# A change to a kernel

A Trainium2 kernel in Tile for eight cores. Each change is traced through the code before it is run; then its result is given, and at the end why.

## The inputs

From the reference program:

~~~python
kernel_name = 'mk_flamingo_gated_d1_seqx_r8_b3f39c'
~~~

The reference program's inputs, by name, type and shape, before any split over the cores:

~~~text
x: bfloat16 [16, 128, 256]
ctx_2048: bfloat16 [16, 128, 256]
g_xattn: bfloat16 [1]
g_ffn: bfloat16 [1]
L0_xattn_ssm_kernel: bfloat16 [16, 256]
L0_xattn_D: bfloat16 [16]
L0_ffn_w_router: bfloat16 [256, 32]
L0_ffn_corr_bias: bfloat16 [32]
L0_ffn_gate_w: bfloat16 [32, 256, 176]
L0_ffn_up_w: bfloat16 [32, 256, 176]
L0_ffn_down_w: bfloat16 [32, 176, 256]
L0_ffn_sh_gate_w: bfloat16 [256, 352]
L0_ffn_sh_up_w: bfloat16 [256, 352]
L0_ffn_sh_down_w: bfloat16 [352, 256]
~~~

## The kernel

This version passes the check below. Lines that stand in the diff are not repeated here, as marked.

~~~python
import numpy as np
import concourse.bass as bass
from concourse import mybir
from concourse.kernels.custom_comms.operand import get_peer_info
from concourse.libnrt import PhysicalAddress, logical_to_physical_core_id
dt = mybir.dt
ALU = mybir.AluOpType
ACT = mybir.ActivationFunctionType
AX = mybir.AxisListType
ET = mybir.EngineType
F32, F32R, BF16, F16, I32 = dt.float32, dt.float32r, dt.bfloat16, dt.float16, dt.int32
E, M, H = 32, 176, 256
EPS = 1e-5
SKIP = 64
ALLC = ("core_a", "core_b", "hbm")
def input_shard_spec():
    return {
        "x": (None, ALLC, None),
        "ctx_2048": (None, ALLC, None),
        "L0_xattn_ssm_kernel": (ALLC, None),
        "L0_xattn_D": (ALLC,),
# ... lines 22 to 38 stand in the diff
    out = outs[0]
# ... lines 40 to 46 stand in the diff
        tc.sbuf_pool(name="work", bufs=1) as sp,
        tc.sbuf_pool(name="ring", bufs=4) as rp,
        tc.psum_pool(name="big", bufs=4) as pg,
        tc.psum_pool(name="small", bufs=2) as pt,
        tc.psum_pool(name="accs", bufs=1) as pa,
    ):
        kpad = cp.tile([2, 384], BF16, name="kpad")
        nc.vector.memset(kpad[:], 0.0)
        warm = cp.tile([128, 512], BF16, name="warm")
        nc.vector.memset(warm[:], 0.0)
        epsc = cp.tile([128, 1], F32, name="epsc")
        nc.vector.memset(epsc[:], EPS)
        c1 = cp.tile([128, 256], BF16, name="c1")
        c2 = cp.tile([128, E + 2], BF16, name="c2")
        xs = sp.tile([128, 2, 256], BF16, name="xs")
        xr = sp.tile([128, 2, 256], BF16, name="xr")
# ... lines 63 to 84 stand in the diff
        nc.sync.dma_start(out=shg[:], in_=ins["L0_ffn_sh_gate_w"].rearrange("(p k) m -> p k m", k=2))
        nc.sync.dma_start(out=shu[:], in_=ins["L0_ffn_sh_up_w"].rearrange("(p k) m -> p k m", k=2))
        for b, (o, w) in enumerate(((0, 112), (112, 128), (240, 112))):
            nc.sync.dma_start(out=shd[0:w, b], in_=ins["L0_ffn_sh_down_w"][o:o + w])
        def warmup(n):
            for _ in range(n):
                w_ = pg.tile([128, 512], F32, name="gu")
# ... lines 92 to 98 stand in the diff
            tp = pt.tile([128, 2, 2, 128], dtype, name="tp")
            for c in range(2):
                for r in range(2):
                    nc.tensor.transpose(tp[:, c, r], src[:, r, 128 * c:128 * c + 128], ident)
# ... lines 103 to 109 stand in the diff
            nc.vector.bn_stats(st[:], xs[:, r])
# ... lines 111 to 120 stand in the diff
        def head_cols(t, c, h):
            return t[:, c].rearrange("s (b h i) -> s b h i", h=2, i=8)[:, :, h]
        def make_kv(eng, h, c):
            k3 = head_cols(kt, c, h)
            eng.tensor_tensor(
                kvs[h][c][:].rearrange("p (i b j) -> p i b j", i=8, j=8),
                k3.rearrange("p b i -> p i b").unsqueeze(3).broadcast_to([128, 8, 16, 8]),
                k3.unsqueeze(1).broadcast_to([128, 8, 16, 8]),
                ALU.mult,
# ... lines 130 to 135 stand in the diff
        def make_toep(h):
            tt = pt.tile([128, 256], F32, name="tp")
            nc.tensor.matmul(tt[:], flip, hank[:, h], start=True, stop=True)
# ... lines 139 to 146 stand in the diff
                sl = slice(512 * n, 512 * n + 512)
                y = pg.tile([128, 512], F32, name="gu")
                for s in range(t + 1):
                    o = 128 * (t - s)
                    nc.tensor.matmul(y[:], toep[:, h, o:o + 128], kvs[h][s][:, sl], start=(s == 0), stop=(s == t))
                ys[h, t, n] = y
        def times_q(h, t, n, via_pool=False):
            if (h, t) not in ps:
                ps[h, t] = sp.tile([128, 1024], F32R, name=f"p{h}{t}")
            y, p = ys[h, t, n], ps[h, t]
            q3 = head_cols(qt, t, h).rearrange("p b i -> p i b")[:, 4 * n:4 * n + 4]
            eng = nc.vector
            if via_pool:
                yc = sp.tile([128, 512], F32, name=f"yc{h}{t}{n}")
                nc.scalar.copy(yc[:], y[:])
                y, eng = yc, nc.gpsimd
            eng.tensor_tensor(
                p[:, 512 * n:512 * n + 512].rearrange("p (i b j) -> p i b j", i=4, j=8),
                y[:].rearrange("p (i b j) -> p i b j", i=4, j=8),
                q3.unsqueeze(3).broadcast_to([128, 4, 16, 8]),
                ALU.mult,
            )
        x1p = [pa.tile([128, 256], F32, name=f"x1p{h}") for h in range(2)]
        def sum_heads(h, t, n):
            for i in range(4 * n, 4 * n + 4):
                nc.tensor.matmul(x1p[h][:, 128 * t:128 * t + 128], ps[h, t][:, 128 * i:128 * i + 128], idr[:], start=False, stop=(i == 7 and t == 1))
# ... lines 173 to 221 stand in the diff
            nc.vector.bn_aggr(mv2[h][:], st[:])
            nc.scalar.activation(sd2[:, h:h + 1], mv2[h][:, 1:2], ACT.Sqrt, bias=epsc[:])
        def norm_apply(h):
            nc.vector.reciprocal(rs2[:, h:h + 1], sd2[:, h:h + 1])
            nc.vector.tensor_scalar(xn[:, h], x1p[h][:], mv2[h][:, 0:1], rs2[:, h:h + 1], ALU.subtract, ALU.mult)
        def norm_transpose(h):
            tp = pt.tile([128, 2, 128], F16, name="tp")
            for k in range(2):
                nc.tensor.transpose(tp[:, k], sub(xn[:], h * 256 + k, [[2, 128]]), idh[:])
            return tp
        lg = pt.tile([128, 2, E], F32, name="tp")
        def logits(h):
# ... lines 234 to 247 stand in the diff
        norm_stats(1)
        nc.scalar.activation(dum[:], sd2[:, 1:2], ACT.Silu)
        norm_apply(1)
# ... lines 251 to 425 stand in the diff
                    return PhysicalAddress.from_phys(logical_to_physical_core_id(chip + r))
                def mask(r):
                    return get_peer_info(peer(r), peer(0)).peer_dma_mask
# ... lines 429 to 440 stand in the diff
~~~

## The check

Each version is built for the chip and then run in the instruction-level simulator with its race detector on. The run must end, and the outputs must be finite and agree with the reference within bounds. A version can fail by a data race, a semaphore race, a deadlock, NaN or inf, wrong values, a read of memory that it has not written, or a refusal by the build. The simulator fills memory that was never written with NaN and refuses most reads of bytes that still belong to an earlier tile. Tile gives a tile its slot at its first write; tiles of one tag take their slots in the order in which the code first writes them, while other ready work may be reordered; a deadlock over slots is found when the kernel is built.

## Change 1, to the kernel above

~~~diff
--- before.py
+++ after.py
@@ -22,17 +22,19 @@
     }
 def sub(ap, offset, dims):
     return bass.AP(ap.tensor, ap.offset + offset, [list(ap.ap[0])] + [list(d) for d in dims])
+NSPEC, NSURE = 2, 4
 def constants():
     import ml_dtypes
     eye = np.eye(128, dtype=np.float32)
-    desc = np.broadcast_to(SKIP - np.arange(E, dtype=np.float32), (128, E))
-    col = (SKIP - np.arange(128, dtype=np.float32))[:, None]
     first = np.concatenate([eye, eye[:, ::-1]], axis=1)
-    second = np.concatenate([desc, np.concatenate([col, col], axis=1)], axis=1)
+    asc = np.broadcast_to(1 + np.arange(E, dtype=np.float32), (128, E))
+    col = np.arange(128, dtype=np.float32)[:, None]
+    second = np.concatenate([asc, col, 1 + col], axis=1)
     return first.astype(ml_dtypes.bfloat16), second.astype(ml_dtypes.bfloat16)
 def kernel(tc, ins, outs):
     with tc.manual_schedule():
         emit(tc, ins, outs)
+GROUPS = ((1, 2), (3, 4), (5, 6), (7,))
 def emit(tc, ins, outs):
     nc = tc.nc
     x, ctx = ins["x"], ins["ctx_2048"]
@@ -40,7 +42,7 @@
     c1_np, c2_np = constants()
     c1_d = nc.inline_tensor(c1_np, name="consts1")
     c2_d = nc.inline_tensor(c2_np, name="consts2")
-    gats = [nc.dram_tensor(f"gathered{r}", [16, 16, 256], BF16) for r in range(1, 8)]
+    gats = [nc.dram_tensor(f"gathered{g[0]}", [16, 16 * len(g), 256], BF16) for g in GROUPS]
     with (
         tc.sbuf_pool(name="const", bufs=1) as cp,
         tc.sbuf_pool(name="wts", bufs=1) as wp,
@@ -63,22 +65,27 @@
         cs = sp.tile([128, 2, 256], BF16, name="cs")
         nc.scalar.dma_start(out=c1[:], in_=c1_d[:, :])
         nc.sync.dma_start(out=cs[:], in_=ctx.rearrange("b (g r) l -> (b g) r l", r=2))
+        nc.sync.dma_start(out=xs[:], in_=x.rearrange("b (g r) l -> (b g) r l", r=2))
         nc.sync.dma_start(out=kpad[:, 127:383], in_=ins["L0_xattn_ssm_kernel"][:, :])
-        nc.sync.dma_start(out=xs[:], in_=x.rearrange("b (g r) l -> (b g) r l", r=2))
         dsk = cp.tile([128, 2], BF16, name="dsk")
         nc.gpsimd.dma_start(out=dsk[:], in_=ins["L0_xattn_D"][:].partition_broadcast(128))
         gx = cp.tile([128, 2], BF16, name="gx")
         nc.gpsimd.dma_start(out=gx[:, 0:1], in_=ins["g_xattn"][:].partition_broadcast(128))
         nc.gpsimd.dma_start(out=gx[:, 1:2], in_=ins["g_ffn"][:].partition_broadcast(128))
+        bias = cp.tile([128, E], BF16, name="bias")
+        nc.gpsimd.dma_start(out=bias[:], in_=ins["L0_ffn_corr_bias"][:].partition_broadcast(128))
         idb, flip = c1[:, 0:128], c1[:, 128:256]
-        desc, col = c2[:, 0:E], c2[:, E:E + 1]
+        asc, col0, col1 = c2[:, 0:E], c2[:, E:E + 1], c2[:, E + 1:E + 2]
         hank = cp.tile([128, 2, 256], BF16, name="hank")
         toep = cp.tile([128, 2, 256], F32R, name="toep")
         for h in range(2):
             src = kpad[h:h + 1, :]
             nc.sync.dma_start(out=hank[:, h], in_=bass.AP(src.tensor, src.offset, [list(src.ap[0]), [1, 128], [1, 256]]))
+        nc.sync.dma_start(out=c2[:], in_=c2_d[:, :])
         for h in range(2):
             nc.sync.dma_start(out=xr[:, h], in_=x[:, 8 * h:8 * h + 8, :])
+        wr = cp.tile([128, 2, E], BF16, name="wr")
+        nc.sync.dma_start(out=wr[:], in_=ins["L0_ffn_w_router"].rearrange("(p k) e -> p k e", k=2))
         shg = wp.tile([128, 2, 352], BF16, name="shg")
         shu = wp.tile([128, 2, 352], BF16, name="shu")
         shd = wp.tile([128, 3, H], BF16, name="shd")
@@ -92,7 +99,7 @@
                 nc.tensor.matmul(w_[:], warm[:, 0:128], warm[:], start=True, stop=True)
         dum = cp.tile([128, 1], F32, name="dum")
         nc.scalar.activation(dum[:], epsc[:], ACT.Sqrt)
-        warmup(7)
+        warmup(4)
         kt = sp.tile([128, 2, 256], BF16, name="kt")
         qt = sp.tile([128, 2, 256], F32, name="qt")
         def transposed(dst, src, dtype, ident):
@@ -103,7 +110,7 @@
             for c in range(2):
                 nc.scalar.copy(dst[:, c].rearrange("s (p r) -> s r p", r=2), tp[:, c])
         transposed(kt, cs, BF16, idb)
-        warmup(3)
+        warmup(4)
         mv = sp.tile([128, 2, 2], F32, name="mv")
         for r in range(2):
             st = sp.tile([128, 6], F32, name=f"st{r}")
@@ -111,10 +118,6 @@
             nc.vector.bn_aggr(mv[:, r], st[:])
         sd = sp.tile([128, 2], F32, name="sd")
         nc.scalar.activation(sd[:].unsqueeze(2), mv[:, :, 1:2], ACT.Sqrt, bias=epsc[:])
-        rs = sp.tile([128, 2], F32, name="rs")
-        nc.vector.reciprocal(rs[:], sd[:])
-        nm = sp.tile([128, 2], F32, name="nm")
-        nc.vector.scalar_tensor_tensor(nm[:].unsqueeze(2), mv[:, :, 0:1], -1.0, rs[:].unsqueeze(2), ALU.mult, ALU.mult)
         idf = cp.tile([128, 128], F32, name="idf")
         nc.gpsimd.tensor_copy(idf[:], idb)
         kvs = [[sp.tile([128, 1024], F32R, name=f"kv{h}{c}") for c in range(2)] for h in range(2)]
@@ -130,6 +133,10 @@
             )
         make_kv(nc.vector, 0, 0)
         make_kv(nc.gpsimd, 0, 1)
+        rs = sp.tile([128, 2], F32, name="rs")
+        nc.vector.reciprocal(rs[:], sd[:])
+        nm = sp.tile([128, 2], F32, name="nm")
+        nc.vector.scalar_tensor_tensor(nm[:].unsqueeze(2), mv[:, :, 0:1], -1.0, rs[:].unsqueeze(2), ALU.mult, ALU.mult)
         q = sp.tile([128, 2, 256], F32, name="q")
         for r in range(2):
             nc.scalar.activation(q[:, r], xs[:, r], ACT.Identity, bias=nm[:, r:r + 1], scale=rs[:, r:r + 1])
@@ -139,8 +146,7 @@
             nc.vector.scalar_tensor_tensor(toep[:, h, 0:128], idb, dsk[:, h:h + 1], tt[:, 0:128], ALU.mult, ALU.add)
             nc.scalar.copy(toep[:, h, 128:256], tt[:, 128:256])
         make_toep(0)
-        warmup(2)
-        transposed(qt, q, F32, idf[:])
+        make_kv(nc.vector, 1, 0)
         ys, ps = {}, {}
         def conv(h, t):
             for n in range(2):
@@ -173,49 +179,43 @@
         def residual(h):
             nc.tensor.matmul(x1p[h][:], idb, xr[:, h], start=True, stop=False)
         conv(0, 0)
+        transposed(qt, q, F32, idf[:])
+        conv(0, 1)
         times_q(0, 0, 0)
         times_q(0, 0, 1)
         make_toep(1)
-        make_kv(nc.vector, 1, 0)
-        conv(0, 1)
+        ns = 2 * NSPEC
+        bias2 = cp.tile([128, E], F32, name="bias2")
+        nc.gpsimd.tensor_scalar(bias2[:], bias[:], 2.0, None, ALU.mult)
+        bm = sp.tile([128, 8], F32, name="bm")
+        bi = sp.tile([128, 8], dt.uint32, name="bi")
+        nc.vector.max(bm[:], bias2[:])
+        nc.vector.max_index(bi[:], bm[:], bias2[:])
         tg = cp.tile([128, 2], F32, name="tg")
         nc.scalar.activation(tg[:], gx[:], ACT.Tanh)
         idr = cp.tile([128, 128], F32R, name="idr")
         nc.gpsimd.tensor_scalar(idr[:], idb, tg[:, 0:1], None, ALU.mult)
-        nc.scalar.activation(dum[:], epsc[:], ACT.Sqrt)
         make_kv(nc.gpsimd, 1, 1)
+        conv(1, 0)
+        residual(0)
+        residual(1)
         times_q(0, 1, 0)
         times_q(0, 1, 1)
-        residual(0)
         sum_heads(0, 0, 0)
         sum_heads(0, 0, 1)
-        conv(1, 0)
+        times_q(1, 0, 0)
+        times_q(1, 0, 1, via_pool=True)
+        nc.scalar.activation(dum[:], epsc[:], ACT.Sqrt)
+        conv(1, 1)
         sum_heads(0, 1, 0)
         sum_heads(0, 1, 1)
-        bias = cp.tile([128, E], BF16, name="bias")
-        wr = cp.tile([128, 2, E], BF16, name="wr")
-        nc.gpsimd.dma_start(out=wr[:], in_=ins["L0_ffn_w_router"].rearrange("(p k) e -> p k e", k=2))
-        nc.gpsimd.dma_start(out=bias[:], in_=ins["L0_ffn_corr_bias"][:].partition_broadcast(128))
-        nc.gpsimd.dma_start(out=c2[:], in_=c2_d[:, :])
-        times_q(1, 0, 0)
-        times_q(1, 0, 1, via_pool=True)
-        idh = cp.tile([128, 128], F16, name="idh")
-        nc.gpsimd.tensor_copy(idh[:], idb)
-        onem = cp.tile([128, 128], BF16, name="onem")
-        nc.gpsimd.memset(onem[:], 1.0)
-        comb = sp.tile([128, 2, 128], BF16, name="comb")
-        nc.gpsimd.memset(comb[:], 0.0)
-        bias2 = cp.tile([128, E], F32, name="bias2")
-        nc.gpsimd.tensor_scalar(bias2[:], bias[:], 2.0, None, ALU.mult)
-        colf = cp.tile([128, 1], F32, name="colf")
-        nc.gpsimd.tensor_copy(colf[:], col)
-        conv(1, 1)
-        x1s = sp.tile([128, 2, 256], F32, name="x1s")
         xn = sp.tile([128, 2, 256], F16, name="xn")
         xnt = sp.tile([128, 2, 256], F16, name="xnt")
         sd2 = sp.tile([128, 2], F32, name="sd2")
         rs2 = sp.tile([128, 2], F32, name="rs2")
         mv2 = [sp.tile([128, 2], F32, name=f"mv2{h}") for h in range(2)]
+        idh = cp.tile([128, 128], F16, name="idh")
+        nc.gpsimd.tensor_copy(idh[:], idb)
         def norm_stats(h):
             st = sp.tile([128, 6], F32, name=f"st2{h}")
             nc.vector.bn_stats(st[:], x1p[h][:])
@@ -234,14 +234,13 @@
             for k in range(2):
                 nc.tensor.matmul(lg[:, h], xnt[:, k, 128 * h:128 * h + 128], wr[:, k], start=(k == 0), stop=(k == 1))
         times_q(1, 1, 0)
+        times_q(1, 1, 1)
         norm_stats(0)
-        times_q(1, 1, 1)
-        residual(1)
         sum_heads(1, 0, 0)
+        sum_heads(1, 0, 1)
         sum_heads(1, 1, 0)
-        sum_heads(1, 0, 1)
+        sum_heads(1, 1, 1)
         norm_apply(0)
-        sum_heads(1, 1, 1)
         tp0 = norm_transpose(0)
         nc.scalar.copy(xnt[:, :, 0:128], tp0[:])
         logits(0)
@@ -251,175 +250,239 @@
         tp1 = norm_transpose(1)
         nc.vector.tensor_copy(xnt[:, :, 128:256], tp1[:])
         logits(1)
-        th = sp.tile([128, 2, E], F32, name="th")
-        nc.scalar.activation(th[:], lg[:], ACT.Tanh, scale=0.5)
-        sc = sp.tile([128, 2, E], F32, name="sc")
-        nc.gpsimd.tensor_scalar(sc[:], th[:], 0.5, 0.5, ALU.mult, ALU.add)
-        for h in range(2):
-            nc.scalar.copy(x1s[:, h], x1p[h][:])
-        acc = [pa.tile([128, 256], F32, name=f"x1p{h}") for h in range(2)]
-        def gate_up(w, lhs):
-            gu = pg.tile([128, 512], F32, name="gu")
-            for f, g in ((0, 0), (256, 1)):
-                for k in range(2):
-                    nc.tensor.matmul(gu[0:w, f:f + 256], lhs(g, k), xnt[:, k], start=(k == 0), stop=(k == 1))
-            sil = rp.tile([128, 256], BF16, name="sil")
-            nc.scalar.activation(sil[0:w], gu[0:w, 0:256], ACT.Silu)
-            return gu, sil
-        def down_mm(a, w, rows, first, last):
-            for h in range(2):
-                nc.tensor.matmul(acc[h][:], a[0:w, 128 * h:128 * h + 128], rows, start=first, stop=last)
-        pending = []
-        for b, (o, w) in enumerate(((0, 112), (112, 128), (240, 112))):
-            gu, sil = gate_up(w, lambda g, k: (shg, shu)[g][:, k, o:o + w])
-            up = rp.tile([128, 256], BF16, name="up")
-            nc.scalar.copy(up[0:w], gu[0:w, 256:512])
-            a = sp.tile([128, 256], BF16, name=f"sha{b}")
-            nc.gpsimd.tensor_tensor(a[0:w], up[0:w], sil[0:w], ALU.mult)
-            pending.append((a, w, shd[0:w, b]))
-        closing = pending.pop()
-        sfc = sp.tile([128, 2, E], F32, name="sfc")
-        nc.vector.tensor_tensor(sfc[:], th[:], bias2[:].unsqueeze(1).broadcast_to([128, 2, E]), ALU.add)
-        s4 = sfc[:].rearrange("p h (g f) -> p (h g) f", f=4)
-        pr = sp.tile([128, 16, 6], F32, name="pr")
-        nc.vector.tensor_tensor(pr[:, :, 0:3], s4[:, :, 0:3], s4[:, :, 1:4], ALU.add)
-        nc.vector.tensor_tensor(pr[:, :, 3:5], s4[:, :, 0:2], s4[:, :, 2:4], ALU.add)
-        nc.vector.tensor_tensor(pr[:, :, 5:6], s4[:, :, 0:1], s4[:, :, 3:4], ALU.add)
-        gs = sp.tile([128, 16], F32, name="gs")
-        nc.vector.tensor_reduce(gs[:], pr[:], AX.X, ALU.max)
-        m8 = sp.tile([128, 2, 8], F32, name="m8")
-        for h in range(2):
-            nc.vector.max(m8[:, h], gs[:, 8 * h:8 * h + 8])
-        low = sp.tile([128, 16], F32, name="low")
-        nc.vector.tensor_tensor(low[:].rearrange("p (h g) -> p h g", h=2), gs[:].rearrange("p (h g) -> p h g", h=2), m8[:, :, 3:4].broadcast_to([128, 2, 8]), ALU.is_lt)
-        mk = sp.tile([128, 2, E], F32, name="mk")
-        nc.vector.scalar_tensor_tensor(mk[:].rearrange("p h (g f) -> p (h g) f", f=4), low[:].unsqueeze(2).broadcast_to([128, 16, 4]), -1e30, s4, ALU.mult, ALU.add)
-        m6 = sp.tile([128, 2, 8], F32, name="m6")
-        for h in range(2):
-            nc.vector.max(m6[:, h], mk[:, h])
-        for h in range(2):
-            nc.vector.scalar_tensor_tensor(comb[:, h, 0:E], mk[:, h], m6[:, h, 5:6], sc[:, h], ALU.is_ge, ALU.mult)
-        oc = pt.tile([128, E], F32, name="tp")
-        for h in range(2):
-            nc.tensor.matmul(oc[:], onem[:], comb[:, h, 0:E], start=(h == 0), stop=(h == 1))
-        combT = sp.tile([128, 256], BF16, name="combT")
-        tpc = pt.tile([128, 2, 128], BF16, name="tp")
-        for h in range(2):
-            nc.tensor.transpose(tpc[:, h], comb[:, h], idb)
-        nc.scalar.copy(combT[:].rearrange("p (h t) -> p h t", h=2), tpc[:])
-        key = sp.tile([128, 4, E], F32, name="key")
-        val = sp.tile([128, E], F32, name="val")
-        sel = sp.tile([128, E], BF16, name="sel")
-        offs = sp.tile([1, E], I32, name="offs")
-        fill = sp.tile([1, E], F32, name="fill")
-        cnt = sp.tile([1, E], F32, name="cnt")
-        num = sp.tile([1, 1], F32, name="num")
-        numi = sp.tile([1, 1], I32, name="numi")
-        nc.vector.scalar_tensor_tensor(key[:, 0], oc[:], 0.0, desc, ALU.is_gt, ALU.mult)
-        for r in range(4):
-            sl = slice(8 * r, 8 * r + 8)
-            v = val[:, sl]
-            nc.vector.max(v, key[:, r])
-            v2 = val[0:1, sl].rearrange("p (c s) -> p s c", s=2)
-            f2 = fill[:, sl].rearrange("p (c s) -> p s c", s=2)
-            o2 = offs[:, sl].rearrange("p (c s) -> p s c", s=2)
-            nc.vector.tensor_scalar(o2[:, 0], v2[:, 0], -1.0, float(SKIP), ALU.mult, ALU.add)
-            nc.vector.scalar_tensor_tensor(f2[:, 1], v2[:, 1], 0.0, v2[:, 0], ALU.is_equal, ALU.mult)
-            nc.vector.tensor_tensor(f2[:, 0], f2[:, 1], v2[:, 1], ALU.add)
-            nc.vector.tensor_scalar(o2[:, 1], f2[:, 0], -1.0, float(SKIP), ALU.mult, ALU.add)
-            nc.vector.tensor_scalar(sel[:, sl], v, colf[:], None, ALU.is_equal)
-            if r == 0:
-                nc.vector.tensor_scalar(cnt[:], key[0:1, 0], 0.0, None, ALU.is_gt)
-                nc.vector.tensor_reduce(num[:], cnt[:], AX.X, ALU.add)
-                nc.vector.tensor_copy(numi[:], num[:])
-            if r < 3:
-                nc.vector.match_replace(key[:, r + 1], v, key[:, r], 0.0)
+        bif = sp.tile([128, ns], F32, name="bif")
+        nc.gpsimd.tensor_copy(bif[:], bi[:, 0:ns])
+        colf = cp.tile([128, 2], F32, name="colf")
+        nc.gpsimd.tensor_copy(colf[:], c2[:, E:E + 2])
+        eqs = sp.tile([128, ns], F32, name="eqs")
+        nc.gpsimd.tensor_scalar(eqs[:], bif[:], colf[:, 0:1], None, ALU.is_equal)
+        seen = sp.tile([128, ns], F32, name="seen")
+        nc.gpsimd.tensor_copy(seen[:, 0:1], eqs[:, 0:1])
+        for s in range(1, ns):
+            nc.gpsimd.tensor_tensor(seen[:, s:s + 1], seen[:, s - 1:s], eqs[:, s:s + 1], ALU.add)
+        sels = sp.tile([128, ns], BF16, name="sels")
+        nc.gpsimd.tensor_copy(sels[:, 0:1], eqs[:, 0:1])
+        fresh = sp.tile([128, ns], F32, name="fresh")
+        nc.gpsimd.tensor_scalar(fresh[:, 1:ns], seen[:, 0:ns - 1], 0.0, None, ALU.is_equal)
+        nc.gpsimd.tensor_tensor(sels[:, 1:ns], eqs[:, 1:ns], fresh[:, 1:ns], ALU.mult)
+        taken = cp.tile([128, E], BF16, name="taken")
+        nc.gpsimd.tensor_scalar(taken[:], idb[:, 0:E], seen[:, ns - 1:ns], -256.0 * SKIP, ALU.mult, ALU.mult)
+        onem = cp.tile([128, 128], BF16, name="onem")
+        nc.gpsimd.memset(onem[:], 1.0)
+        comb = sp.tile([128, 2, 128], BF16, name="comb")
+        nc.gpsimd.memset(comb[:], 0.0)
+        htg = cp.tile([128, 1], F32, name="htg")
+        nc.gpsimd.tensor_scalar(htg[:], tg[:, 1:2], 0.5, None, ALU.mult)
         why = "slots past the last used pair hold an index out of bounds on purpose: their load is skipped"
-        gw, uw, dw = [], [], []
-        for c in range(16):
-            g_ = wp.tile([128, 2, 2, M], BF16, name=f"gw{c}")
-            u_ = wp.tile([128, 2, 2, M], BF16, name=f"uw{c}")
-            d_ = wp.tile([128, 3, H], BF16, name=f"dw{c}")
-            gw.append(g_); uw.append(u_); dw.append(d_)
+        def load_pair(name, slots, pool_rows):
+            g_ = wp.tile([128, 2, 2, M], BF16, name=f"gw{name}")
+            u_ = wp.tile([128, 2, 2, M], BF16, name=f"uw{name}")
+            d_ = wp.tile([128, 3, H], BF16, name=f"dw{name}")
             for s in range(2):
-                slot = offs[0:1, 2 * c + s:2 * c + s + 1]
-                o = nc.values_load(slot, engines=(ET.SP,), skip_runtime_bounds_check_because=why)
-                op = nc.values_load(slot, engines=(ET.Pool,), skip_runtime_bounds_check_because=why)
-                def ld(eng, dst, src):
-                    eng.dma_start(out=dst, in_=src, bounds_check="skip_entire_dma")
+                o = nc.values_load(slots[s], engines=(ET.SP,), skip_runtime_bounds_check_because=why)
+                op = nc.values_load(slots[s], engines=(ET.Pool,), skip_runtime_bounds_check_because=why) if pool_rows else None
+                def ld(pool, dst, rows):
+                    eng, v = (nc.gpsimd, op) if pool else (nc.sync, o)
+                    src = ins["L0_ffn_down_w"][bass.ds(v, 1)].rearrange("e m h -> (e m) h")
+                    eng.dma_start(out=dst, in_=src[rows], bounds_check="skip_entire_dma")
                 for t_, nm_ in ((g_, "L0_ffn_gate_w"), (u_, "L0_ffn_up_w")):
-                    ld(nc.sync, t_[:, s].rearrange("p k m -> p (k m)"), ins[nm_][bass.ds(o, 1)].rearrange("e (p k) m -> (e p) (k m)", k=2))
-                rows = lambda v: ins["L0_ffn_down_w"][bass.ds(v, 1)].rearrange("e m h -> (e m) h")
+                    src = ins[nm_][bass.ds(o, 1)].rearrange("e (p k) m -> (e p) (k m)", k=2)
+                    nc.sync.dma_start(out=t_[:, s].rearrange("p k m -> p (k m)"), in_=src, bounds_check="skip_entire_dma")
                 if s == 0:
-                    if c % 2:
-                        ld(nc.sync, d_[0:112, 0], rows(o)[0:112])
-                    else:
-                        ld(nc.gpsimd, d_[0:112, 0], rows(op)[0:112])
-                    ld(nc.gpsimd, d_[0:64, 1], rows(op)[112:176])
+                    ld(pool_rows > 3, d_[0:112, 0], slice(0, 112))
+                    ld(pool_rows > 2, d_[0:64, 1], slice(112, 176))
                 else:
-                    ld(nc.gpsimd, d_[64:128, 1], rows(op)[0:64])
-                    ld(nc.gpsimd, d_[0:112, 2], rows(op)[64:176])
-        def combine_rows(c):
-            cbp = pt.tile([128, 2, 256], F32, name="tp")
-            for s in range(2):
-                g = 2 * c + s
-                nc.tensor.matmul(cbp[:, s], sel[:, g:g + 1].broadcast_to([128, 128]), combT[:], start=True, stop=True)
-            cbs = rp.tile([128, 2, 256], BF16, name="cbs")
-            nc.scalar.copy(cbs[:], cbp[:])
-            return cbs
-        started = [False]
-        def flush(queue, keep):
-            while len(queue) > keep:
-                a, w, rows = queue.pop(0)
-                down_mm(a, w, rows, not started[0], False)
-                started[0] = True
-        def routed(c, queue, cbs, more):
-            raw = (gw[c], uw[c])
-            mid = [rp.tile([128, 2, 2, 64], BF16, name=f"mid{g}") for g in range(2)]
-            nxt = None
-            for b, (w, lhs, mults) in enumerate((
-                (112, lambda g, k: raw[g][:, 0, k, 0:112], ((0, 112, 0),)),
-                (112, lambda g, k: raw[g][:, 1, k, 64:176], ((0, 112, 1),)),
-                (128, lambda g, k: mid[g][:, k].rearrange("p s m -> p (s m)"), ((0, 64, 0), (64, 128, 1))),
-            )):
-                gu, sil = gate_up(w, lhs)
-                a = rp.tile([128, 256], BF16, name="a")
+                    ld(pool_rows > 1, d_[64:128, 1], slice(0, 64))
+                    ld(pool_rows > 0, d_[0:112, 2], slice(64, 176))
+            return g_, u_, d_
+        bii = sp.tile([1, ns], I32, name="bii")
+        nc.gpsimd.tensor_copy(bii[:], bif[0:1, :])
+        spec = [load_pair(f"s{c}", [bii[0:1, 2 * c + s:2 * c + s + 1] for s in range(2)], 0) for c in range(NSPEC)]
+        def middle(eng_copy, wts, pool, name):
+            mids = []
+            for g in range(2):
+                m_ = pool.tile([128, 2, 2, 64], BF16, name=f"{name}{g}")
+                eng_copy(m_[:], sub(wts[g][:], 112, [[176, 2], [240, 2], [1, 64]]))
+                mids.append(m_)
+            return mids
+        smid = [middle(nc.gpsimd.tensor_copy, spec[c], sp, f"smid{c}") for c in range(NSPEC)]
+        gaps = [g[:, :, :] for g in gats]
+        with tc.collective(replica_groups=[list(range(8))], shared_outs=gaps, sems=len(GROUPS)) as cc:
+            th = sp.tile([128, 2, E], F32, name="th")
+            nc.scalar.activation(th[:], lg[:], ACT.Tanh, scale=0.5)
+            sc = sp.tile([128, 2, E], F32, name="sc")
+            nc.gpsimd.tensor_scalar(sc[:], th[:], 1.0, htg[:], ALU.add, ALU.mult)
+            def gate_up(w, lhs):
+                gu = pg.tile([128, 512], F32, name="gu")
+                for f, g in ((0, 0), (256, 1)):
+                    for k in range(2):
+                        nc.tensor.matmul(gu[0:w, f:f + 256], lhs(g, k), xnt[:, k], start=(k == 0), stop=(k == 1))
+                return gu
+            def gated(gu, w, pool, name):
+                sil = rp.tile([128, 256], BF16, name="sil")
+                nc.scalar.activation(sil[0:w], gu[0:w, 0:256], ACT.Silu)
+                a = pool.tile([128, 256], BF16, name=name)
                 nc.vector.tensor_tensor(a[0:w], gu[0:w, 256:512], sil[0:w], ALU.mult)
-                a2 = rp.tile([128, 256], BF16, name="a2") if c < 5 else sp.tile([128, 256], BF16, name=f"a2_{c}_{b}")
+                return a
+            def gated_off_vector(gu, w, name, scale=None):
+                sil = rp.tile([128, 256], BF16, name="sil")
+                nc.scalar.activation(sil[0:w], gu[0:w, 0:256], ACT.Silu)
+                up = rp.tile([128, 256], BF16, name="up")
+                if scale is None:
+                    nc.scalar.copy(up[0:w], gu[0:w, 256:512])
+                else:
+                    nc.scalar.activation(up[0:w], gu[0:w, 256:512], ACT.Copy, scale=scale[0:w])
+                a = sp.tile([128, 256], BF16, name=name)
+                nc.gpsimd.tensor_tensor(a[0:w], up[0:w], sil[0:w], ALU.mult)
+                return a
+            def down_mm(a, w, rows, last=False):
+                for h in range(2):
+                    nc.tensor.matmul(x1p[h][:], a[0:w, 128 * h:128 * h + 128], rows, start=False, stop=last, skip_group_check=True)
+            def flush(queue, keep):
+                while len(queue) > keep:
+                    down_mm(*queue.pop(0))
+            def pair_blocks(wts, mid):
+                g_, u_, d_ = wts
+                raw = (g_, u_)
+                return (
+                    (112, lambda g, k: raw[g][:, 0, k, 0:112], ((0, 112, 0),), d_[0:112, 0]),
+                    (112, lambda g, k: raw[g][:, 1, k, 64:176], ((0, 112, 1),), d_[0:112, 2]),
+                    (128, lambda g, k: mid[g][:, k].rearrange("p s m -> p (s m)"), ((0, 64, 0), (64, 128, 1)), d_[:, 1]),
+                )
+            def combine_rows(selectors):
+                cbp = pt.tile([128, 2, 256], F32, name="tp")
+                for s in range(2):
+                    nc.tensor.matmul(cbp[:, s], selectors[s].broadcast_to([128, 128]), combT[:], start=True, stop=True)
+                cbs = rp.tile([128, 2, 256], BF16, name="cbs")
+                nc.scalar.copy(cbs[:], cbp[:])
+                return cbs
+            def weigh(a, mults, cbs, a2):
                 for lo, hi, s in mults:
                     nc.vector.tensor_tensor(a2[lo:hi], a[lo:hi], cbs[lo:hi, s], ALU.mult)
+                return a2
+            pending, early = [], []
+            for b, (o, w) in enumerate(((0, 112), (112, 128), (240, 112))):
+                gu = gate_up(w, lambda g, k: (shg, shu)[g][:, k, o:o + w])
+                a = gated_off_vector(gu, w, f"sha{b}", tg[:, 1:2])
+                pending.append((a, w, shd[0:w, b]))
+            blocks = [pair_blocks(spec[c], smid[c]) for c in range(NSPEC)]
+            for b in range(2):
+                w, lhs, mults, rows = blocks[0][b]
+                early.append((gated_off_vector(gate_up(w, lhs), w, f"ea{b}"), w, mults, rows))
+            sfc = sp.tile([128, 2, E], F32, name="sfc")
+            nc.vector.tensor_tensor(sfc[:], th[:], bias2[:].unsqueeze(1).broadcast_to([128, 2, E]), ALU.add)
+            s4 = sfc[:].rearrange("p h (g f) -> p (h g) f", f=4)
+            pr = sp.tile([128, 16, 6], F32, name="pr")
+            nc.vector.tensor_tensor(pr[:, :, 0:3], s4[:, :, 0:3], s4[:, :, 1:4], ALU.add)
+            nc.vector.tensor_tensor(pr[:, :, 3:5], s4[:, :, 0:2], s4[:, :, 2:4], ALU.add)
+            nc.vector.tensor_tensor(pr[:, :, 5:6], s4[:, :, 0:1], s4[:, :, 3:4], ALU.add)
+            gs = sp.tile([128, 16], F32, name="gs")
+            nc.vector.tensor_reduce(gs[:], pr[:], AX.X, ALU.max)
+            m8 = sp.tile([128, 2, 8], F32, name="m8")
+            for h in range(2):
+                nc.vector.max(m8[:, h], gs[:, 8 * h:8 * h + 8])
+            low = sp.tile([128, 16], F32, name="low")
+            nc.vector.tensor_tensor(low[:].rearrange("p (h g) -> p h g", h=2), gs[:].rearrange("p (h g) -> p h g", h=2), m8[:, :, 3:4].broadcast_to([128, 2, 8]), ALU.is_lt)
+            mk = sp.tile([128, 2, E], F32, name="mk")
+            nc.vector.scalar_tensor_tensor(mk[:].rearrange("p h (g f) -> p (h g) f", f=4), low[:].unsqueeze(2).broadcast_to([128, 16, 4]), -1e30, s4, ALU.mult, ALU.add)
+            m6 = sp.tile([128, 2, 8], F32, name="m6")
+            for h in range(2):
+                nc.vector.max(m6[:, h], mk[:, h])
+            use = sp.tile([128, 2, E], BF16, name="use")
+            nc.vector.tensor_tensor(use[:], mk[:], m6[:, :, 5:6].broadcast_to([128, 2, E]), ALU.is_ge)
+            nc.vector.tensor_tensor(comb[:, :, 0:E], use[:], sc[:], ALU.mult)
+            oc = pt.tile([128, E], F32, name="tp")
+            nc.tensor.matmul(oc[:], onem[:], taken[:], start=True, stop=False)
+            for h in range(2):
+                nc.tensor.matmul(oc[:], onem[:], use[:, h], start=False, stop=(h == 1))
+            combT = sp.tile([128, 256], BF16, name="combT")
+            tpc = pt.tile([128, 2, 128], BF16, name="tp")
+            for h in range(2):
+                nc.tensor.transpose(tpc[:, h], comb[:, h], idb)
+            nc.scalar.copy(combT[:].rearrange("p (h t) -> p h t", h=2), tpc[:])
+            key = sp.tile([128, 4, E], F32, name="key")
+            val = sp.tile([128, E], F32, name="val")
+            sel = sp.tile([128, E], BF16, name="sel")
+            offs = sp.tile([1, E], I32, name="offs")
+            miss = sp.tile([1, E], F32, name="miss")
+            num = sp.tile([1, 1], F32, name="num")
+            numi = sp.tile([1, 1], I32, name="numi")
+            nc.vector.scalar_tensor_tensor(key[:, 0], oc[:], 0.0, asc, ALU.is_gt, ALU.mult)
+            def slot_round(r):
+                sl = slice(8 * r, 8 * r + 8)
+                v = val[:, sl]
+                if r:
+                    nc.vector.match_replace(key[:, r], val[:, 8 * r - 8:8 * r], key[:, r - 1], 0.0)
+                nc.vector.max(v, key[:, r])
+                if 4 * r < NSURE:
+                    nc.vector.tensor_scalar(offs[:, sl], v[0:1], -1.0, 0.0, ALU.add, ALU.max)
+                else:
+                    v2 = val[0:1, sl].rearrange("p (c s) -> p s c", s=2)
+                    m2 = miss[:, sl].rearrange("p (c s) -> p s c", s=2)
+                    o2 = offs[:, sl].rearrange("p (c s) -> p s c", s=2)
+                    nc.vector.tensor_scalar(m2[:, 0], v2[:, 0], 0.0, float(SKIP + 1), ALU.is_equal, ALU.mult)
+                    nc.vector.tensor_scalar(m2[:, 1], v2[:, 1], -1.0, 0.0, ALU.add, ALU.max)
+                    nc.vector.scalar_tensor_tensor(o2[:, 0], v2[:, 0], -1.0, m2[:, 0], ALU.add, ALU.add)
+                    nc.vector.tensor_tensor(o2[:, 1], m2[:, 1], m2[:, 0], ALU.add)
+                nc.vector.tensor_scalar(sel[:, sl], v, colf[:, 1:2], None, ALU.is_equal)
+            slot_round(0)
+            routed_w = [load_pair(c, [offs[0:1, 2 * c + s:2 * c + s + 1] for s in range(2)], 4 - c % 2) for c in range(16)]
+            cba = combine_rows([sels[:, s:s + 1] for s in range(2)])
+            w, lhs, mults, rows = blocks[0][2]
+            early.append((gated_off_vector(gate_up(w, lhs), w, "ea2"), w, mults, rows))
+            flush(pending, 2)
+            cbb = combine_rows([sels[:, 2 + s:3 + s] for s in range(2)])
+            for b, (a, w, mults, rows) in enumerate(early):
+                wb, lhs, mb, rb = blocks[1][b]
+                gu = gate_up(wb, lhs)
+                a2 = weigh(a, mults, cba, sp.tile([128, 256], BF16, name=f"eb{b}"))
+                flush(pending, 2)
+                pending.append((a2, w, rows))
+                early[b] = (gated(gu, wb, sp, f"ec{b}"), wb, mb, rb)
+            for b, (a, w, mults, rows) in enumerate(early):
+                a2 = weigh(a, mults, cbb, sp.tile([128, 256], BF16, name=f"ed{b}"))
                 if b == 0:
-                    for g in range(2):
-                        nc.scalar.copy(mid[g][:], sub(raw[g][:], 112, [[176, 2], [240, 2], [1, 64]]))
-                flush(queue, 1)
-                queue.append((a2, w, dw[c][0:w, (0, 2, 1)[b]]))
-                if b == 1 and more:
-                    nxt = combine_rows(c + 1)
-            return nxt
-        cbs = combine_rows(0)
-        sure = 6
-        for c in range(sure):
-            cbs = routed(c, pending, cbs, c + 1 < sure)
-        nexp = nc.values_load(numi[0:1, 0:1], engines=(ET.PE, ET.Activation, ET.DVE), min_val=0, max_val=E)
-        def rest(groups, queue):
-            if not groups:
-                flush(queue, 0)
-                return
-            with tc.If(nexp > 2 * groups[0][0]) as cmp:
-                mine = list(queue)
-                cb = combine_rows(groups[0][0])
-                for c in groups[0]:
-                    cb = routed(c, mine, cb, c != groups[0][-1])
-                rest(groups[1:], mine)
-            with cmp.Else():
-                flush(list(queue), 0)
-        rest([[6], [7], [8], [9], [10, 11], [12, 13, 14, 15]], pending)
-        down_mm(*closing, False, True)
-        fin = [sp.tile([128, 256], BF16, name=f"fin{h}") for h in range(2)]
-        for h in range(2):
-            nc.vector.scalar_tensor_tensor(fin[h][:], acc[h][:], tg[:, 1:2], x1s[:, h], ALU.mult, ALU.add)
-        gaps = [g[:, :, :] for g in gats]
-        with tc.collective(replica_groups=[list(range(8))], shared_outs=gaps, sems=7) as cc:
+                    cbs = combine_rows([sel[:, s:s + 1] for s in range(2)])
+                flush(pending, 1)
+                pending.append((a2, w, rows))
+            def routed(c, queue, cbs, more):
+                mid = middle(nc.scalar.copy, routed_w[c], rp, "mid")
+                nxt = None
+                for b, (w, lhs, mults, rows) in enumerate(pair_blocks(routed_w[c], mid)):
+                    a = gated(gate_up(w, lhs), w, rp, "a")
+                    a2 = weigh(a, mults, cbs, rp.tile([128, 256], BF16, name="a2") if c < NSURE - 1 else sp.tile([128, 256], BF16, name=f"a2_{c}_{b}"))
+                    flush(queue, 1)
+                    queue.append((a2, w, rows))
+                    if b == 1 and more:
+                        nxt = combine_rows([sel[:, 2 * c + 2 + s:2 * c + 3 + s] for s in range(2)])
+                return nxt
+            for c in range(NSURE):
+                cbs = routed(c, pending, cbs, c + 1 < NSURE)
+                if c < 3:
+                    slot_round(c + 1)
+                if c == 0:
+                    isact = sp.tile([1, E], F32, name="isact")
+                    nc.vector.tensor_scalar(isact[:], key[0:1, 0], 0.0, None, ALU.is_gt)
+                    nc.vector.tensor_reduce(num[:], isact[:], AX.X, ALU.add)
+                    nc.vector.tensor_copy(numi[:], num[:])
+            nexp = nc.values_load(numi[0:1, 0:1], engines=(ET.PE, ET.Activation, ET.DVE), min_val=0, max_val=E)
+            def rest(groups, queue):
+                if not groups:
+                    flush(queue, 0)
+                    return
+                with tc.If(nexp > 2 * groups[0][0]) as cmp:
+                    mine = list(queue)
+                    c0 = groups[0][0]
+                    cb = combine_rows([sel[:, 2 * c0 + s:2 * c0 + 1 + s] for s in range(2)])
+                    for c in groups[0]:
+                        cb = routed(c, mine, cb, c != groups[0][-1])
+                    rest(groups[1:], mine)
+                with cmp.Else():
+                    flush(list(queue), 0)
+            rest([[4], [5], [6], [7], [8], [9], [10, 11], [12, 13, 14, 15]], pending)
+            fin = [sp.tile([128, 256], BF16, name=f"fin{h}") for h in range(2)]
+            nc.scalar.copy(fin[0][:], x1p[0][:])
+            nc.vector.tensor_copy(fin[1][:], x1p[1][:])
             for arm in tc.SwitchCoreId([ET.Pool, ET.SP, ET.Activation], n=128):
                 chip = arm.logical - arm.logical % 8
                 def peer(r):
@@ -429,12 +492,14 @@
                 r = arm.logical % 8
                 if r:
                     to = peer(0)
+                    n = [r in g for g in GROUPS].index(True)
                     for h in range(2):
-                        cc.remote_dma(gaps[r - 1][:, 8 * h:8 * h + 8, :], fin[h][:], remote_sem=cc.sems[r - 1], pid=to.pnc, routing_id=to.rid, dma_engine_mask=mask(r))
+                        row = 16 * (r - GROUPS[n][0]) + 8 * h
+                        cc.remote_dma(gaps[n][:, row:row + 8, :], fin[h][:], remote_sem=cc.sems[n], pid=to.pnc, routing_id=to.rid, dma_engine_mask=mask(r))
                 else:
-                    for h in range(2):
-                        nc.sync.dma_start(out=out[:, 8 * h:8 * h + 8, :], in_=fin[h][:])
+                    nc.scalar.dma_start(out=out[:, 0:8, :], in_=fin[0][:])
+                    nc.sync.dma_start(out=out[:, 8:16, :], in_=fin[1][:])
                     cc.wait_entry_barrier(synchronizes=[])
-                    for k in range(1, 8):
-                        cc.wait_inc(cc.sems[k - 1], 2 * mask(k).bit_count(), acquire=[gaps[k - 1]])
-                        (nc.scalar if k % 2 else nc.sync).dma_start(out=out[:, 16 * k:16 * k + 16, :], in_=gaps[k - 1])
+                    for n, g in enumerate(GROUPS):
+                        cc.wait_inc(cc.sems[n], sum(2 * mask(k).bit_count() for k in g), acquire=[gaps[n]])
+                        (nc.scalar if n % 2 else nc.sync).dma_start(out=out[:, 16 * g[0]:16 * g[-1] + 16, :], in_=gaps[n])
~~~

### Trace

1. The diff, hunk by hunk.
 - Constants: `asc` = 1+e, `col` = p, `1 + col`; `c2` stays 34 wide.
 - Gathers: four DRAM tensors by `GROUPS`, instead of seven.
 - Loads: `xs`, `bias`, `c2`, `wr` move earlier. Warmups shrink.
 - Front: `rs`, `nm`, `make_kv`, `transposed(qt...)`, convs, residuals and head sums change order (tags "gu", "tp", banks `x1p0`, `x1p1`).
 - Speculation: `bias2`, `bm`, `bi`, `bif`, `eqs`, `seen`, `sels`, `taken`, `bii`, two pairs of weights, `smid`.
 - Collective: opened before the experts, `sems=len(GROUPS)`.
 - Experts: accumulation continues in `x1p`. `slot_round(r)` fills `val`, `offs`, `sel` eight columns at a time. `routed_w` loads 16 pairs. `NSURE` = 4.
 - Tail: `fin` copies, grouped sends and waits.

2. Constants. `np.concatenate([asc, col, 1 + col], axis=1)` is 32+1+1 = 34 = E+2. The largest value is 128, exact in bf16. `key` holds e+1 and `colf[:, 1:2]` holds p+1, so `sel` picks expert p. An empty slot has v = 0 and matches no partition.

3. "gu" has 4 slots. `conv(0, 0)` and `conv(0, 1)` take all four. Could `conv(1, 0)` block for ever? `times_q(0, 0, 0)` and `times_q(0, 0, 1)` free two of them and are written before it; their `qt` comes from `transposed`, which PE runs before `conv(0, 1)`. `conv(1, 1)` needs `times_q(0, 1, *)`, also earlier. No cycle.

4. PSUM accumulation. `residual(h)` has start=True over 256 fp32 columns of its own bank, setting those bits on all quadrants. `sum_heads` and then `down_mm` use start=False. By the Trainium skill's PSUM page the stop mark has no effect on the bits, so `down_mm` adds to x1. Banks: 4 + 2 + 2 = 8. The norms read `x1p` under tracked dependencies before the first `down_mm`. This addition is sound.

5. Scale. `sc` = (th+1)·0.5·tg, so `comb` carries the gate, and the shared blocks take it through `scale=scale[0:w]`. The final multiplication by tg has gone, and x1 is already in the bank. The arithmetic agrees.

6. Speculative pairs. `bi` comes from `max_index` after `max` on 32 columns. Who writes `bii` before `values_load`? `nc.gpsimd.tensor_copy(bii[:], bif[0:1, :])`, all four columns. With `pool_rows` = 0 every `ld` uses `nc.sync` and `o`, and `d_` gets 0:112, both halves of block 1, and 0:112 again. `taken` puts −16384 on each chosen expert against a count of at most 256, so `oc` > 0 leaves it out. `fresh[:, 1:ns]` is written before it is read.

7. `middle` starts at 112 with steps 176 (k) and 240 (s): s=1 begins at 352 = 112+240, the first 64 columns of slot 1. Correct. `pair_blocks` maps rows to `d_` blocks 0, 2, 1, as formerly.

8. `slot_round(0)`: r = 0, 4·0 < 4, so `offs[:, 0:8]` is written with max(v−1, 0). For r = 1 to 3 the other arm runs: a pair whose first v is 0 gets 64 and 65, a lone second slot gets expert 0. The formulas are right. The question is when these rounds run.

9. Order of the lines: first `slot_round(0)`, then
`routed_w = [load_pair(c, [offs[0:1, 2 * c + s:2 * c + s + 1] for s in range(2)], 4 - c % 2) for c in range(16)]`.
The comprehension runs at once for all 16 values of c.
 - c = 0: `offs[0:1, 0:1]` and `1:2`, written by round 0.
 - c = 3: columns 6 and 7, written by round 0.
 - c = 4: columns 8 and 9. Written by whom?
 - c = 15: columns 30 and 31.
The only other writers of `offs` are the rounds called by `if c < 3: slot_round(c + 1)`, inside `for c in range(NSURE)`. That loop stands after `routed_w`, `cba`, `cbb` and both `early` loops. Round 1 writes columns 8 to 15, round 2 columns 16 to 23, round 3 columns 24 to 31.

10. Does another line fill `offs` first? It is created as `sp.tile([1, E], I32, name="offs")` with no memset, and work has bufs=1 with this name used once. Could the framework move the later write ahead of the load? Dependencies follow the order in which accesses are traced: the `values_load` of column 8 comes first, so round 1's write becomes a write after that read and waits for it. The loads on SP, and on Pool since `pool_rows` is 3 or 4, therefore read 4-byte words never written. This holds on every schedule.

11. What follows if such a word were let through: the DMA would take an unrelated index or skip, and `[4]` in `rest` would use weights that do not match `sel`. The read itself comes before that. The old code ran all four rounds before the first `values_load`.

12. Other places. `match_replace` in round r reads `val` and `key` of round r−1, both written. `num` reads `key[0:1, 0]`, which later rounds leave alone. The queue: `pending` holds 3 and `flush(pending, 2)` pops one; the tuples have three entries throughout, and `early` is weighed by `cba` or `cbb` matching its pair.

13. Collective tail. Group (1, 2): rows 0 to 15 and 16 to 31 of a [16, 32, 256] tensor, sent to `out[:, 16:48]`; group (7,) fills 112:128. Each semaphore has one wait, for the sum of `2 * mask(k).bit_count()` over its members, so no partial set meets it. Core 0 writes `out` 0:8 from ACT and 8:16 from SP, disjoint rows.

14. Space: weights 18 × 4352 = 78336 bytes, plus roughly 90 KiB of the rest, well below the 208 KiB usable. No refusal is expected there. How the builder treats `tc.If` inside the collective is not shown by any line.

15. Weighing: the certain fault is the load of `offs` columns 8 to 31 before rounds 1 to 3 write them. It is met at c = 4 of `routed_w`, ahead of any output comparison. The forecast is a read of memory never written.

Verdict before the run: it reads memory that it has not written, or goes out of bounds (chance of passing: 4 in 100).

### Result

The version read memory that it had not written, or went out of bounds.

~~~text
concourse.bass_interp.WorkerFailure: Worker process crashed during simulation: 1 (exit code 1), 2 (exit code 1), 3 (exit code 1), 4 (exit code 1), 5 (exit code 1), 6 (exit code 1), 7 (exit code 1), 8 (exit code 1)
Worker 1 raised RuntimeError: Attempt to read data for sbuf tensor offs_502 (id: 107) accessed memory that's uninitialized
(The other workers' errors are in this exception's `raised`, and on stderr.)
~~~

## Trying a fix

Step 9 found it: the message's SBUF tensor `offs_502` is `offs`, first read unwritten at columns 8 and 9 by `routed_w` at c = 4. Each later group of four loads must follow its own `slot_round`; placing it there keeps the new interleaving of rounds and experts.

~~~diff
--- before.py
+++ after.py
@@ -427,5 +427,5 @@
                 nc.vector.tensor_scalar(sel[:, sl], v, colf[:, 1:2], None, ALU.is_equal)
             slot_round(0)
-            routed_w = [load_pair(c, [offs[0:1, 2 * c + s:2 * c + s + 1] for s in range(2)], 4 - c % 2) for c in range(16)]
+            routed_w = [load_pair(c, [offs[0:1, 2 * c + s:2 * c + s + 1] for s in range(2)], 4 - c % 2) for c in range(4)]
             cba = combine_rows([sels[:, s:s + 1] for s in range(2)])
             w, lhs, mults, rows = blocks[0][2]
@@ -461,4 +461,6 @@
                 if c < 3:
                     slot_round(c + 1)
+                    for k in range(4 * c + 4, 4 * c + 8):
+                        routed_w.append(load_pair(k, [offs[0:1, 2 * k + s:2 * k + s + 1] for s in range(2)], 4 - k % 2))
                 if c == 0:
                     isact = sp.tile([1, E], F32, name="isact")
~~~

Round 0 covers pairs 0 to 3, which are all that `routed` takes inside the loop. Rounds 1 to 3 each fill eight columns before four more pairs are loaded, so all 16 exist before `rest`. Names, tile sizes and load counts stay the same. The main risk is a second fault behind the first, in the speculative weighting, the conditional arms or the grouped sends, none of which the failed run is known to have completed. Chance of passing: 77 in 100.

The patched version passed the check.

The passing run confirms that every load of `offs` now follows the round that writes its columns, and that no second fault shows in this check; the patched version was not run on a chip. The patch cures the fault and adds no order beyond that need. It gives up only the single line that issued all 16 pairs; the interleaved rounds stay. The two hunks were tested together, neither alone.

## Why change 1 failed

A later write is no source for an earlier read: by the order in which the code traces its accesses, it is ordered after that read. The kernel before change 1 was protected because its four-round loop wrote all 32 columns of `offs` before its first `values_load` of that tile.

A chip would be harmed too (not run): leftover words would choose the experts or skip the loads through `bounds_check="skip_entire_dma"`, while `sel` names other experts, so any used pair from pair 4 on would likely multiply wrong weights; pairs 0 to 3 take columns that round 0 wrote.

The trace in hindsight. Step 9 decided it, by running the comprehension to c = 4 against the columns that round 0 wrote; step 10 closed the two escapes, a memset and a reordered write. Recounted: an empty pair gets 64 and 65; 18 × 4352 = 78336 bytes. "roughly 90 KiB of the rest" in step 14 was too low: the printed tiles outside the 18 pairs come to roughly 105 KiB, and the total, about 182 KiB, still lies under 208 KiB. The patched version settles the open doubt there about `tc.If` inside the collective: it builds and passes in the simulator with that form kept.

To carry over. When the writes that fill a tile part by part are moved, list the part that each read takes, `values_load` included, and check that the write of that part stands before the read in the code.
